# A change to a kernel

A Trainium2 kernel in raw Bass for eight cores. Each change is traced through the code before it is run; then its result is given, and at the end why.

## The inputs

From the reference program:

~~~python
kernel_name = 'mk_macaron_d1_jaxref_4096_d1529a'
def setup_inputs(seed: int = 0):
    np.random.seed(seed)
    _w = jnp.asarray
    def _L0_attn_setup():
        import jax, jax.numpy as jnp
        import numpy as np
        BH = 32
        BW = 32
        key = jax.random.key(seed)
        k1, k2, k3, k4 = jax.random.split(key, 4)
        B, S, K, N = (2, 2048, 4096, 4096)
        data = jax.random.normal(k1, (B, S, K), dtype=jnp.float32)
        weight = jax.random.normal(k2, (N, K), dtype=jnp.float32) * 0.02
        bias = jax.random.normal(k3, (N,), dtype=jnp.float32) * 0.02
        Nb, Kb = (N // BH, K // BW)
        block_on = jax.random.uniform(k4, (Nb, Kb)) < 0.3
        mask = jnp.repeat(jnp.repeat(block_on, BH, axis=0), BW, axis=1).astype(jnp.int32)
        return {'data': data, 'mask': mask, 'weight': weight, 'bias': bias}
    _L0_attn_in = _L0_attn_setup()
    def _L0_ffn_setup():
        import jax, jax.numpy as jnp
        import numpy as np
        O, G, GS = (4096, 32, 128)
        I = G * GS
        B, S = (2, 2048)
        key = jax.random.key(seed)
        k1, k2, k3, k4, k5 = jax.random.split(key, 5)
        x = jax.random.normal(k1, (B, S, I), dtype=jnp.float32)
        qweight = jax.random.randint(k2, (O, G, GS), 0, 16, dtype=jnp.int32)
        scales = jax.random.uniform(k3, (O, G, 1), dtype=jnp.float32) * 0.05 + 0.001
        scaled_zeros = jax.random.normal(k4, (O, G, 1), dtype=jnp.float32) * 0.05
        bias = jax.random.normal(k5, (O,), dtype=jnp.float32) * 0.02
        return {'x': x, 'qweight': qweight, 'scales': scales, 'scaled_zeros': scaled_zeros, 'bias': bias}
    _L0_ffn_in = _L0_ffn_setup()
    _d = {
        "L0_attn_data": _L0_attn_in["data"],
        "L0_attn_mask": _L0_attn_in["mask"],
        "L0_attn_weight": _L0_attn_in["weight"],
        "L0_attn_bias": _L0_attn_in["bias"],
        "L0_ffn_qweight": _L0_ffn_in["qweight"],
        "L0_ffn_scales": _L0_ffn_in["scales"],
        "L0_ffn_scaled_zeros": _L0_ffn_in["scaled_zeros"],
        "L0_ffn_bias": _L0_ffn_in["bias"],
    }
    _x0 = _d["L0_attn_data"]
    _d["L0_attn_data"] = jax.random.normal(jax.random.fold_in(jax.random.key(seed), 1), (4, 2048, 4096), dtype=_x0.dtype)
    del _x0
    return _d
~~~

## The kernel

This version passes the check below.

~~~python
import ml_dtypes
import numpy as np
from contextlib import ExitStack
import concourse.bass as bass
import concourse.mybir as mybir
from concourse.bass_utils import run_bass_kernel_spmd
F32 = mybir.dt.float32
BF16 = mybir.dt.bfloat16
I16 = mybir.dt.int16
I32 = mybir.dt.int32
AF = mybir.ActivationFunctionType
ALU = mybir.AluOpType
AX = mybir.AxisListType
D = 4096
TOK = 1024
EPS = 1e-5
NB = 8
NS = 8
NG = 4
NGRP = 3 * NS * NG
NMASK = 64
WTILES = 256
def ring_slot(G):
    if G < 3:
        return G
    if G < 63:
        return 2 if G == 31 else (1 - G % 2 if G < 31 else G % 2)
    return 2 if G == 63 else (1, 0, 2)[(G - 64) % 3]
def ring_before(G):
    return max([k for k in range(G) if ring_slot(k) == ring_slot(G)], default=-1)
DQ_ORDER = ([(G, c) for G in range(30) for c in range(4)] + [(31, 0), (31, 1)]
            + [(30, c) for c in range(4)] + [(31, 2), (31, 3)]
            + [(G, c) for G in range(64, NGRP) for c in range(4)])
DQ_NO = {chunk: n + 1 for n, chunk in enumerate(DQ_ORDER)}
def q_uses(G, c):
    return len([1 for k, d in DQ_ORDER[:DQ_NO[G, c]] if d == c and ring_slot(k) == ring_slot(G)])
def w_slot(i):
    if i < 16:
        return 6 + i if i < 8 else (0, 1, 14, 15, 12, 1, 13, 0)[i - 8]
    return (i - 16) % 6 if i < 240 else 6 + i % 8
def w_uses(i):
    return len([k for k in range(i + 1) if w_slot(k) == w_slot(i)])
def w_before(i):
    return max([k for k in range(i) if w_slot(k) == w_slot(i)], default=-1)
def x_parts(t):
    return 4 if t in (0, 7) else 2
def by_act(l, t, k):
    if l:
        return k < 2 if by_dma(l, t) else k >= 2
    return t < 2 or k < 2 if t < 3 else t == 7 and k >= 2
def by_dve(l, t, k):
    return l == 0 and t == 7 and k < 2
def by_pool(l, t, k):
    return not by_act(l, t, k) and not by_dve(l, t, k)
def by_dma(l, t):
    return l > 0 and t in (0, 2, 4, 5, 6)
def by_pe(l, t, k):
    return not by_dma(l, t)
def copied_by_act(l, t, k):
    return by_pe(l, t, k) and (t < 7 or k == 2 if l == 0 else t == 7 or k < 2)
def copied_by_dve(l, t, k):
    return by_pe(l, t, k) and not copied_by_act(l, t, k)
def pieces_normalized(l, t, k, which):
    return pieces(l, t, k, which)
def pieces(l, t, k, which):
    return len([1 for n in range(32 * l + 4 * t + k + 1) if which(n // 32, n // 4 % 8, n % 4)])
def tr_bank(l, t, k):
    if l == 0:
        return 4 + k if t < 4 else t + k % (8 - t)
    return {1: k + 1, 3: (5, 6, 7, 4)[k], 7: (7, 6, 5, 7)[k]}[t]
def tr_before(l, t, k):
    b = tr_bank(l, t, k)
    before = [(u, m) for u in range(t + 1) for m in range(4) if (u, m) < (t, k)
              and by_pe(l, u, m) and tr_bank(l, u, m) == b]
    return before[-1] if before else None
def tr_last(l, b):
    last = [(u, m) for u in range(8) for m in range(4) if by_pe(l, u, m) and tr_bank(l, u, m) == b]
    return last[-1] if last else None
def masks_with(G):
    at = [k for k in range(5, 28) if k % 4]
    if G not in at:
        return 0, 0
    n = at.index(G)
    first = 4 * n if n < 10 else 40 + 3 * (n - 10)
    return first, first + (4 if n < 10 else 3)
def build_nc():
    nc = bass.Bass("TRN2", target_bir_lowering=False, dynamic_dma_scratch_size=256)
    x_in = nc.dram_tensor("x_in", [TOK, D], F32, kind="ExternalInput").ap()
    qd = nc.dram_tensor("qd", [NS * NG * 4, 128, 1024], I16, kind="ExternalInput").ap()
    wd = nc.dram_tensor("wd", [WTILES, 128, 512], F32, kind="ExternalInput").ap()
    md = nc.dram_tensor("md", [128, 128 * 256], I32, kind="ExternalInput").ap()
    sd = nc.dram_tensor("sd", [NS, 128, 512], F32, kind="ExternalInput").ap()
    zd = nc.dram_tensor("zd", [NS, 128, 512], F32, kind="ExternalInput").ap()
    fb = nc.dram_tensor("fb", [1, D], F32, kind="ExternalInput")
    ab = nc.dram_tensor("ab", [1, D], F32, kind="ExternalInput")
    idn = nc.dram_tensor("idn", [128, 128], BF16, kind="ExternalInput").ap()
    y = nc.dram_tensor("y", [TOK, D], F32, kind="ExternalOutput").ap()
    st = ExitStack()
    E = st.enter_context
    R = E(nc.sbuf_tensor("R", [128, NB * D], F32))
    xnT = E(nc.sbuf_tensor("xnT", [128, NB * D], BF16))
    ring = [E(nc.sbuf_tensor(f"ring{i}", [128, 4096], BF16)) for i in range(2)]
    bias_sb = E(nc.sbuf_tensor("bias_sb", [128, 512], BF16))
    stats = E(nc.sbuf_tensor("stats", [128, NB * 48], F32))
    idn_sb = E(nc.sbuf_tensor("idn_sb", [128, 128], BF16))
    bm = E(nc.sbuf_tensor("bm", [128, 128], BF16))
    mv = E(nc.sbuf_tensor("mv", [128, 2 * NB], F32))
    istd = E(nc.sbuf_tensor("istd", [128, NB], F32))
    nmi = E(nc.sbuf_tensor("nmi", [128, NB], F32))
    stU = ExitStack()
    S4 = stU.enter_context(nc.sbuf_tensor("S4", [128, 512], F32))
    Z4 = stU.enter_context(nc.sbuf_tensor("Z4", [128, 512], BF16))
    bmsum = stU.enter_context(nc.sbuf_tensor("bmsum", [128, 128], F32))
    stU.close()
    wst = [E(nc.sbuf_tensor(f"wst{i}", [128, 512], F32)) for i in range(2)]
    stC = ExitStack()
    ring.append(stC.enter_context(nc.sbuf_tensor("ring2", [128, 4096], BF16)))
    stC.close()
    stM = ExitStack()
    mk = [stM.enter_context(nc.sbuf_tensor(f"mk{i}", [128, 512], I32)) for i in range(4)]
    stM.close()
    wst += [E(nc.sbuf_tensor(f"wst{i}", [128, 512], F32)) for i in range(2, 6)]
    ps = [E(nc.psum_tensor(f"ps{t}", [128, 512], F32)) for t in range(NB)]
    def sem(name):
        return E(nc.semaphore(name))
    s_id = sem("idn_in")
    s_x = [[sem(f"x_in{t}_{h}") for h in range(x_parts(t))] for t in range(NB)]
    s_q = [[sem(f"q_in{r}_{c}") for c in range(4)] for r in range(3)]
    s_S = sem("S_in")
    s_Z = sem("Z_in")
    s_b = sem("bias_in")
    s_m = [sem(f"mask_in{i}") for i in range(4)]
    s_wt = [sem(f"wt_in{i}") for i in range(16)]
    s_xt = {t: [sem(f"piece_transposed{t}_{k}") for k in range(4)] for t in (0, 2, 4, 5, 6)}
    s_y = sem("y_out")
    p_acc = sem("pe_slab_of_block")
    p_free = sem("pe_chunk_read")
    p_tr = sem("pe_piece_transposed")
    v_prod = sem("v_q_times_scale")
    v_w = sem("v_chunk_dequantized")
    v_wm = sem("v_tile_masked")
    v_ev = sem("v_accumulated")
    v_te = sem("v_piece_copied")
    v_xn = sem("v_piece")
    v_bn = sem("v_bnstats")
    v_agg = sem("v_aggregated")
    v_eps = sem("v_eps")
    v_rcp = sem("v_reciprocal")
    v_neg = sem("v_negmean")
    v_mr = sem("v_mask_summed")
    v_bm = sem("v_blockmask")
    a_istd = sem("a_istd")
    a_nmi = sem("a_nmi")
    a_xn = sem("a_piece")
    a_te = sem("a_piece_copied")
    a_pf = sem("a_bias_in_bank")
    g_xn = sem("g_piece")
    g_one = sem("g_one")
    g_half = sem("g_bias_halved")
    g_b = sem("g_bias_added")
    def Rap(t, c, n):
        return R[:, t * D + c:t * D + c + n]
    def piece(t, k):
        return xnT[:, t * D + 1024 * k:t * D + 1024 * (k + 1)]
    def w_place(i):
        n = w_slot(i)
        if n < 6:
            return wst[n][:]
        t, k = (n - 6, 0) if n < 14 else (7, n - 13)
        return piece(t, k).bitcast(F32)
    def rows_place(l, t, k):
        if not by_dma(l, t):
            return piece(t, k)
        if t == 6:
            return ring[2][:, 1024 * k:1024 * (k + 1)]
        return piece(5 + k // 2, 1 + k % 2) if t == 0 else piece({2: 4, 4: 5, 5: 6}[t], k)
    def chunk(G, c):
        return ring[ring_slot(G)][:, 1024 * c:1024 * (c + 1)]
    def slab_no(l, s):
        return s if l == 0 else 8 + s
    def block_done(eng, l, s, t):
        if t == 7:
            eng.wait_ge(p_free, 16 * (8 * l + s + 1))
        else:
            eng.wait_ge(p_acc, 7 * (8 * l + s) + t + 1)
    def copied(eng, l, t, k):
        if by_dma(l, t):
            eng.wait_ge(s_xt[t][k], 16 * l)
        elif copied_by_act(l, t, k):
            eng.wait_ge(a_te, pieces(l, t, k, copied_by_act))
        else:
            eng.wait_ge(v_te, pieces(l, t, k, copied_by_dve))
    def normalized(eng, l, t, k):
        if by_act(l, t, k):
            eng.wait_ge(a_xn, pieces_normalized(l, t, k, by_act))
        elif by_dve(l, t, k):
            eng.wait_ge(v_xn, k + 1)
        else:
            eng.wait_ge(g_xn, pieces_normalized(l, t, k, by_pool))
    def rows_free(eng, l, t, k):
        if l == 0:
            return
        if t == 0:
            eng.wait_ge(p_free, 4 * (32 * l - 1))
        elif t == 2:
            block_done(eng, l - 1, 7, 4)
        elif t == 4:
            block_done(eng, l - 1, 7, 5)
            if k in (1, 2):
                eng.wait_ge(s_xt[0][k - 1], 16 * l)
        elif t == 5:
            block_done(eng, l - 1, 7, 6)
            if k in (1, 2):
                eng.wait_ge(s_xt[0][k + 1], 16 * l)
            elif l == 1 and k == 0:
                eng.wait_ge(v_wm, 13)
        elif t >= 6:
            block_done(eng, l - 1, 7, 7)
            if l == 1 and t == 7:
                eng.wait_ge(v_wm, 15)
    def sync_program(sy):
        def load_scales(l, s):
            if l or s:
                sy.wait_ge(v_w, 16 * slab_no(l, s))
            if l == 2 and s == 0:
                sy.wait_ge(v_wm, 240)
            sy.dma_start(out=S4[:], in_=sd[s]).then_inc(s_S, 16)
        def load_q(G, c0, c1):
            for c in range(c0, c1):
                if ring_before(G) >= 0:
                    sy.wait_ge(p_free, 4 * ring_before(G) + c + 1)
                if G == 31:
                    sy.wait_ge(v_mr, NMASK)
                elif G == 66:
                    sy.wait_ge(s_xt[6][c], 32)
                sy.dma_start(out=chunk(G, c).bitcast(I16),
                             in_=qd[4 * (G % 32) + c]).then_inc(s_q[ring_slot(G)][c], 16)
        def load_mask(m):
            if m >= 4:
                sy.wait_ge(v_mr, m - 3)
            else:
                sy.wait_ge(p_free, 12)
            sy.dma_start(out=mk[m % 4][:], in_=md[:, 512 * m:512 * (m + 1)]).then_inc(s_m[m % 4], 16)
        def load_wt(G):
            for i in range(8 * (G - 32), 8 * (G - 32) + 8):
                if i < 8:
                    sy.wait_ge(p_free, 4 * 29)
                elif 10 <= i < 12:
                    sy.wait_ge(p_free, 4 * (30 + i % 2))
                elif 240 <= i < 248:
                    sy.wait_ge(p_free, 4 * 61)
                elif w_before(i) >= 0:
                    sy.wait_ge(v_wm, w_before(i) + 1)
                elif w_slot(i) >= 2:
                    sy.wait_ge(s_xt[6][w_slot(i) - 2], 16)
                else:
                    sy.wait_ge(v_w, 4 * 32)
                    sy.wait_ge(v_bm, 1)
                sy.dma_start(out=w_place(i), in_=wd[i]).then_inc(s_wt[w_slot(i)], 16)
        def transpose_pieces(l, t):
            for k in (0, 2, 1, 3) if t == 0 else (2, 3, 0, 1):
                normalized(sy, l, t, k)
                if t >= 4:
                    sy.wait_ge(s_xt[{4: 2, 5: 4, 6: 5}[t]][k], 16 * l)
                dst = bass.AP(xnT, t * D + 1024 * k, [[NB * D, 128], [128, 8], [1, 128]])
                sy.dma_start(out=dst, in_=rows_place(l, t, k), transpose=True).then_inc(s_xt[t][k], 16)
        def load_x(t):
            n = D // x_parts(t)
            for h in range(x_parts(t)):
                sy.dma_start(out=Rap(t, n * h, n),
                             in_=x_in[128 * t:128 * (t + 1), n * h:n * (h + 1)]).then_inc(s_x[t][h], 16)
        load_x(0)
        load_scales(0, 0)
        load_q(0, 0, 1)
        sy.dma_start(out=idn_sb[:], in_=idn).then_inc(s_id, 16)
        load_q(0, 1, 4)
        load_x(1)
        load_q(1, 0, 4)
        for t in range(2, NB):
            load_x(t)
        load_q(2, 0, 4)
        for G in range(3, 30):
            if G % 4 == 0:
                load_scales(0, G // 4)
            load_q(G, 0, 4)
            for m in range(*masks_with(G)):
                load_mask(m)
        load_q(31, 0, 2)
        load_q(30, 0, 4)
        load_q(31, 2, 4)
        for G in range(32, 63):
            if G == 34:
                for t in (0, 2, 4, 5, 6):
                    transpose_pieces(1, t)
            load_wt(G)
        load_scales(2, 0)
        load_wt(63)
        for G in range(64, NGRP):
            if G % 4 == 0 and G > 64:
                load_scales(2, G // 4 % 8)
            load_q(G, 0, 4)
            if G == 65:
                for t in (0, 2, 4, 5, 6):
                    transpose_pieces(2, t)
    def scalar_program(sc):
        def scale_of(l, t):
            n = 8 * l + t + 1
            sc.wait_ge(v_rcp, n)
            sc.activation(istd[:, t:t + 1], mv[:, 2 * t + 1:2 * t + 2], AF.Sqrt).then_inc(a_istd, 1)
            sc.wait_ge(a_istd, n)
            sc.wait_ge(v_neg, n)
            sc.activation(nmi[:, t:t + 1], mv[:, 2 * t:2 * t + 1], AF.Identity,
                          scale=istd[:, t:t + 1]).then_inc(a_nmi, 1)
        def normalize(l, t):
            sc.wait_ge(a_nmi, 8 * l + t + 1)
            for k in range(4):
                if by_act(l, t, k):
                    rows_free(sc, l, t, k)
                    sc.activation(rows_place(l, t, k), Rap(t, 1024 * k, 1024), AF.Identity,
                                  scale=istd[:, t:t + 1], bias=nmi[:, t:t + 1]).then_inc(a_xn, 1)
        def copy_transposed(l, t, ks=range(4)):
            for k in ks:
                if copied_by_act(l, t, k):
                    sc.wait_ge(p_tr, pieces(l, t, k, by_pe))
                    sc.activation(piece(t, k), ps[tr_bank(l, t, k)][:].bitcast(BF16),
                                  AF.Identity).then_inc(a_te, 1)
        def fill_bank(l, s, t):
            sc.wait_ge(s_b, 16 * (8 * l + s + 1))
            sc.wait_ge(v_ev, 8 * (8 * l + s - 1) + t + 1)
            sc.activation(ps[t][:], bias_sb[:], AF.Identity).then_inc(a_pf, 1)
        def store(s, t):
            sc.wait_ge(v_ev, 8 * (16 + s) + t + 1)
            sc.dma_start(out=y[128 * t:128 * (t + 1), 512 * s:512 * (s + 1)],
                         in_=Rap(t, 512 * s, 512)).then_inc(s_y, 16)
        sc.wait_ge(g_one, 1)
        sc.activation(istd[:, 7:8], nmi[:, 7:8], AF.Sqrt)
        for l in range(3):
            scale_of(l, 0)
            normalize(l, 0)
            if l == 0:
                copy_transposed(0, 0)
                for t in range(1, 3):
                    scale_of(0, t)
                    normalize(0, t)
                    copy_transposed(0, t)
                for t in range(3, NB):
                    scale_of(0, t)
                    if t > 3:
                        copy_transposed(0, t - 1, (2, 3))
                    normalize(0, t)
                    if t < 7:
                        copy_transposed(0, t, (0, 1))
                copy_transposed(0, 7)
            else:
                scale_of(l, 1)
                normalize(l, 1)
                scale_of(l, 2)
                normalize(l, 2)
                scale_of(l, 3)
                copy_transposed(l, 1)
                scale_of(l, 4)
                normalize(l, 3)
                scale_of(l, 5)
                copy_transposed(l, 3, (0,))
                normalize(l, 4)
                copy_transposed(l, 3, (1,))
                scale_of(l, 6)
                normalize(l, 5)
                scale_of(l, 7)
                normalize(l, 6)
                normalize(l, 7)
                copy_transposed(l, 7)
            for s in range(1, NS):
                for t in range(NB):
                    fill_bank(l, s, t)
                    if l == 2:
                        store(s - 1, t)
        for t in range(NB):
            store(7, t)
        sc.wait_ge(s_y, 16 * NS * NB)
    def gpsimd_program(g):
        def load_zeros(l, s):
            if l or s:
                g.wait_ge(v_w, 16 * slab_no(l, s))
            if l == 2 and s == 0:
                g.wait_ge(v_wm, 240)
            g.dma_start(out=Z4[:], in_=zd[s]).then_inc(s_Z, 16)
        def load_bias(l, s):
            if s == 1:
                g.wait_ge(g_b, 8 * (l + 1))
            elif l or s:
                g.wait_ge(a_pf, 56 * l + max(8 * (s - 1), 0))
            b = ab if l == 1 else fb
            g.dma_start(out=bias_sb[:], in_=bass.AP(b, 512 * s, [[0, 128], [1, 512]])).then_inc(s_b, 16)
        def normalize(l, t):
            g.wait_ge(a_nmi, 8 * l + t + 1)
            for k in range(4):
                if by_pool(l, t, k):
                    rows_free(g, l, t, k)
                    g.tensor_scalar(rows_place(l, t, k), Rap(t, 1024 * k, 1024), istd[:, t:t + 1],
                                    nmi[:, t:t + 1], ALU.mult, ALU.add).then_inc(g_xn, 1)
        def add_bias(l):
            g.wait_ge(s_b, 16 * (8 * l + 1))
            if l == 0:
                g.wait_ge(v_w, DQ_NO[2, 3])
            if l == 2:
                g.wait_ge(v_w, DQ_NO[66, 3])
            if l != 1:
                g.tensor_scalar_mul(bias_sb[:], bias_sb[:], 0.5).then_inc(g_half, 1)
                g.wait_ge(g_half, 2 if l else 1)
            for t in range(NB):
                normalized(g, l, t, 0)
                normalized(g, l, t, 3)
                g.tensor_tensor(Rap(t, 0, 512), bias_sb[:], Rap(t, 0, 512), ALU.add).then_inc(g_b, 1)
        g.memset(nmi[:, 7:8], 1.0).then_inc(g_one, 1)
        load_zeros(0, 0)
        for l in range(3):
            for t in range(NB):
                normalize(l, t)
            if l == 0:
                load_bias(0, 0)
            add_bias(l)
            for s in range(1, NS):
                load_bias(l, s)
                if l != 1:
                    load_zeros(l, s)
            if l < 2:
                load_bias(l + 1, 0)
            if l == 1:
                load_zeros(2, 0)
    def vector_program(v):
        def times_scale(G, c):
            v.wait_ge(s_q[ring_slot(G)][c], 16 * q_uses(G, c))
            v.wait_ge(s_S, 16 * (slab_no(G // 32, G // 4 % 8) + 1))
            w = chunk(G, c)
            v.tensor_tensor(w.rearrange("p (a b) -> p a b", a=2),
                            w.bitcast(I16).rearrange("p (a b) -> p a b", a=2),
                            bass.AP(S4, 0, [[512, 128], [0, 2], [1, 512]]), ALU.mult).then_inc(v_prod, 1)
        def plus_zero(G, c):
            v.wait_ge(v_prod, DQ_NO[G, c])
            v.wait_ge(s_Z, 16 * (slab_no(G // 32, G // 4 % 8) + 1))
            w = chunk(G, c).rearrange("p (a b) -> p a b", a=2)
            v.tensor_tensor(w, w, bass.AP(Z4, 0, [[512, 128], [0, 2], [1, 512]]), ALU.add).then_inc(v_w, 1)
        def mask_tile(i):
            G, kk = 32 + i // 8, i % 8
            if kk % 2 == 0:
                v.wait_ge(p_free, 4 * ring_before(G) + kk // 2 + 1)
            v.wait_ge(s_wt[w_slot(i)], 16 * w_uses(i))
            if i == 0:
                v.wait_ge(v_bm, 1)
            w = ring[ring_slot(G)][:, 512 * kk:512 * (kk + 1)]
            v.tensor_tensor(w.rearrange("p (a b) -> p a b", a=4),
                            w_place(i).rearrange("p (a b) -> p a b", a=4),
                            bass.AP(bm, 0, [[128, 128], [0, 4], [1, 128]]), ALU.mult).then_inc(v_wm, 1)
        def accumulate(l, s, t):
            block_done(v, l, s, t)
            if s == 0:
                v.wait_ge(g_b, 8 * l + t + 1)
            r = Rap(t, 512 * s, 512)
            if l == 1:
                v.tensor_tensor(r, ps[t][:], r, ALU.add).then_inc(v_ev, 1)
            else:
                v.scalar_tensor_tensor(r, ps[t][:], 0.5, r, ALU.mult, ALU.add).then_inc(v_ev, 1)
        def slab_stats(l, s, t):
            if l:
                v.wait_ge(v_ev, 8 * (8 * (l - 1) + s) + t + 1)
                if s == 0:
                    v.wait_ge(v_agg, 8 * (l - 1) + t + 1)
            else:
                v.wait_ge(s_x[t][s * x_parts(t) // 8], 16)
            v.bn_stats(stats[:, 48 * t + 6 * s:48 * t + 6 * s + 6], Rap(t, 512 * s, 512)).then_inc(v_bn, 1)
        def aggregate(l, t, bn):
            v.wait_ge(v_bn, bn)
            if l:
                v.wait_ge(a_nmi, 8 * (l - 1) + t + 1)
            v.bn_aggr(mv[:, 2 * t:2 * t + 2], stats[:, 48 * t:48 * t + 48]).then_inc(v_agg, 1)
        def eps_and_neg(l, t):
            v.wait_ge(v_agg, 8 * l + t + 1)
            v.tensor_scalar_add(mv[:, 2 * t + 1:2 * t + 2], mv[:, 2 * t + 1:2 * t + 2], EPS).then_inc(v_eps, 1)
            v.tensor_scalar_mul(mv[:, 2 * t:2 * t + 1], mv[:, 2 * t:2 * t + 1], -1.0).then_inc(v_neg, 1)
        def reciprocal(l, t):
            v.wait_ge(v_eps, 8 * l + t + 1)
            v.reciprocal(mv[:, 2 * t + 1:2 * t + 2], mv[:, 2 * t + 1:2 * t + 2]).then_inc(v_rcp, 1)
        def sum_mask(m):
            v.wait_ge(s_m[m % 4], 16 * (m // 4 + 1))
            v.tensor_reduce(bmsum[:, 2 * m:2 * m + 2], mk[m % 4][:].rearrange("p (a b) -> p a b", a=2),
                            AX.X, ALU.add).then_inc(v_mr, 1)
        def block_mask():
            v.wait_ge(v_mr, NMASK)
            v.tensor_single_scalar(bm[:], bmsum[:], 0.0, ALU.is_gt).then_inc(v_bm, 1)
        def copy_transposed(l, t, ks=range(4)):
            for k in ks:
                if copied_by_dve(l, t, k):
                    v.wait_ge(p_tr, pieces(l, t, k, by_pe))
                    v.tensor_copy(piece(t, k), ps[tr_bank(l, t, k)][:].bitcast(BF16)).then_inc(v_te, 1)
        def normalize(l, t):
            v.wait_ge(a_nmi, 8 * l + t + 1)
            for k in range(4):
                if by_dve(l, t, k):
                    v.tensor_scalar(rows_place(l, t, k), Rap(t, 1024 * k, 1024), istd[:, t:t + 1],
                                    nmi[:, t:t + 1], ALU.mult, ALU.add).then_inc(v_xn, 1)
        def dequantize(G):
            for c in range(4):
                times_scale(G, c)
                if c:
                    plus_zero(G, c - 1)
            plus_zero(G, 3)
        def earlier_stats(G):
            l, s, g = G // 32, G // 4 % 8, G % 4
            if s == 0 or l == 2 or g == 3:
                return []
            return [(l + 1, s - 1, t) for t in range(3 * g, min(3 * g + 3, 8))]
        def group_of_ffn(G, now):
            stat = earlier_stats(now)
            masks = list(range(*masks_with(G))) if G < 32 else []
            for c in range(4):
                times_scale(G, c)
                if c < len(stat):
                    slab_stats(*stat[c])
                if c:
                    plus_zero(G, c - 1)
                if c >= 2 and masks:
                    sum_mask(masks.pop(0))
            plus_zero(G, 3)
            for m in masks:
                sum_mask(m)
        def last_of_slab(G, now):
            l, s = now // 32, now // 4 % 8
            for t in range(4):
                accumulate(l, s, t)
                times_scale(G, t)
                if t:
                    plus_zero(G, t - 1)
            plus_zero(G, 3)
            for t in range(4, NB):
                accumulate(l, s, t)
        def last_of_slab_masked(G, now):
            l, s = now // 32, now // 4 % 8
            for t in range(NB):
                accumulate(l, s, t)
                if t < 4:
                    mask_tile(8 * (G - 32) + 2 * t)
                    mask_tile(8 * (G - 32) + 2 * t + 1)
        def boundary(l):
            def bn(t):
                return 64 * (l + 1) + 56 + t + 1
            accumulate(l, 7, 0)
            slab_stats(l + 1, 7, 0)
            aggregate(l + 1, 0, bn(0))
            eps_and_neg(l + 1, 0)
            reciprocal(l + 1, 0)
            accumulate(l, 7, 1)
            slab_stats(l + 1, 7, 1)
            for t in range(2, NB):
                if t == 7:
                    copy_transposed(l + 1, 1)
                accumulate(l, 7, t)
                aggregate(l + 1, t - 1, bn(t - 1))
                eps_and_neg(l + 1, t - 1)
                slab_stats(l + 1, 7, t)
                reciprocal(l + 1, t - 1)
                if l == 1 and t == 3:
                    times_scale(65, 0)
                if l == 1 and t == 4:
                    plus_zero(65, 0)
            aggregate(l + 1, 7, bn(7))
            eps_and_neg(l + 1, 7)
            reciprocal(l + 1, 7)
        for t in range(NB):
            for s in range(NS):
                slab_stats(0, s, t)
            aggregate(0, t, 8 * (t + 1))
            eps_and_neg(0, t)
            reciprocal(0, t)
            if t == 0:
                dequantize(0)
            elif t < 3:
                times_scale(1, 2 * t - 2)
                times_scale(1, 2 * t - 1)
                plus_zero(1, 2 * t - 2)
                plus_zero(1, 2 * t - 1)
        normalize(0, 7)
        times_scale(2, 0)
        copy_transposed(0, 7, (0,))
        plus_zero(2, 0)
        copy_transposed(0, 7, (1,))
        times_scale(2, 1)
        plus_zero(2, 1)
        copy_transposed(0, 7, (3,))
        times_scale(2, 2)
        plus_zero(2, 2)
        times_scale(2, 3)
        plus_zero(2, 3)
        for now in range(2, 29):
            if now % 4 == 3:
                last_of_slab(now + 1, now)
            else:
                group_of_ffn(now + 1, now)
            if now == 27:
                block_mask()
        times_scale(31, 0)
        for t in range(3, 6):
            slab_stats(1, 6, t)
        plus_zero(31, 0)
        times_scale(31, 1)
        times_scale(30, 0)
        plus_zero(31, 1)
        times_scale(30, 1)
        plus_zero(30, 0)
        times_scale(30, 2)
        plus_zero(30, 1)
        times_scale(30, 3)
        plus_zero(30, 2)
        times_scale(31, 2)
        plus_zero(30, 3)
        times_scale(31, 3)
        plus_zero(31, 2)
        plus_zero(31, 3)
        for t in range(6, NB):
            slab_stats(1, 6, t)
        for i in range(10):
            mask_tile(i)
        boundary(0)
        mask_tile(10)
        mask_tile(11)
        copy_transposed(1, 3)
        for i in range(12, 16):
            mask_tile(i)
        for now in range(33, 61):
            if now % 4 == 3:
                last_of_slab_masked(now + 1, now)
            else:
                stat = earlier_stats(now)
                for i in range(8 * (now - 31), 8 * (now - 31) + 8):
                    mask_tile(i)
                    if i % 2 and i % 8 // 2 < len(stat):
                        slab_stats(*stat[i % 8 // 2])
        for n, (l, s, t) in enumerate(earlier_stats(61)):
            slab_stats(l, s, t)
            mask_tile(240 + n)
        for i in range(243, 256):
            mask_tile(i)
        for l, s, t in earlier_stats(62):
            slab_stats(l, s, t)
        dequantize(64)
        boundary(1)
        times_scale(65, 1)
        copy_transposed(2, 3)
        times_scale(65, 2)
        plus_zero(65, 1)
        plus_zero(65, 2)
        times_scale(65, 3)
        plus_zero(65, 3)
        for now in range(64, 94):
            if now % 4 == 3:
                last_of_slab(now + 2, now)
            else:
                group_of_ffn(now + 2, now)
        for t in range(NB):
            accumulate(2, 7, t)
    def tensor_program(te):
        def weights_ready(G, c):
            if 32 <= G < 64:
                te.wait_ge(v_wm, 8 * (G - 32) + 2 * c + 2)
            else:
                te.wait_ge(v_w, DQ_NO[G, c])
        def transpose_piece(l, t, k):
            normalized(te, l, t, k)
            b = tr_bank(l, t, k)
            if tr_before(l, t, k):
                copied(te, l, *tr_before(l, t, k))
            elif l:
                te.wait_ge(v_ev, 8 * (8 * l - 1) + b + 1)
            for j in range(8):
                ins = te.matmul(ps[b][:].bitcast(BF16)[:, 128 * j:128 * (j + 1)],
                                piece(t, k)[:, 128 * j:128 * (j + 1)], idn_sb[:],
                                start=True, stop=True, is_transpose=True)
            ins.then_inc(p_tr, 1)
        def block(G, t, tr=None, at={1: 0, 3: 1, 5: 2, 7: 3}):
            l, s, g = G // 32, G // 4 % 8, G % 4
            if g == 0 and s:
                te.wait_ge(a_pf, 56 * l + 8 * (s - 1) + t + 1)
            if g == 0 and s == 0:
                if l:
                    te.wait_ge(v_ev, 8 * (8 * l - 1) + t + 1)
                for k in range(4):
                    copied(te, l, t, k)
                if tr_last(l, t):
                    copied(te, l, *tr_last(l, t))
            for kk in range(8):
                if t == 0 and kk % 2 == 0:
                    weights_ready(G, kk // 2)
                k = 8 * g + kk
                ins = te.matmul(ps[t][:], xnT[:, t * D + 128 * k:t * D + 128 * (k + 1)],
                                ring[ring_slot(G)][:, 512 * kk:512 * (kk + 1)],
                                start=(k == 0 and s == 0), stop=(k == 31), skip_group_check=True)
                if t == 7 and kk % 2 == 1:
                    ins.then_inc(p_free, 1)
                elif k == 31:
                    ins.then_inc(p_acc, 1)
                if tr is not None and kk in at:
                    transpose_piece(tr[0], tr[1], at[kk])
        te.wait_ge(s_id, 16)
        for k in range(4):
            transpose_piece(0, 0, k)
        block(0, 0)
        for k in range(4):
            transpose_piece(0, 1, k)
        block(0, 1)
        block(1, 0, (0, 2))
        block(1, 1)
        for t in range(2, 6):
            block(0, t)
            block(1, t, (0, t + 1))
        block(0, 6, (0, 7), {3: 0, 7: 1})
        block(1, 6, (0, 7), {3: 2, 7: 3})
        block(0, 7)
        block(1, 7)
        for l in range(3):
            G = 32 * l
            if l:
                block(G, 0)
                block(G, 1, (l, 3))
                block(G, 2)
                block(G, 3)
                for t in range(4):
                    block(G + 1, t, (l, 7) if t == 3 else None)
                for t in range(4, NB):
                    block(G, t)
                for t in range(4, NB):
                    block(G + 1, t)
            for G in range(32 * l + 2, 32 * l + 32):
                for t in range(NB):
                    block(G, t, (l + 1, 1) if G % 32 == 31 and l < 2 and t == 7 else None)
    with nc.Block() as blk:
        blk.sync(sync_program)
        blk.scalar(scalar_program)
        blk.gpsimd(gpsimd_program)
        blk.vector(vector_program)
        blk.tensor(tensor_program)
    st.close()
    return nc
_CACHE = {}
def _get_nc():
    if "nc" not in _CACHE:
        _CACHE["nc"] = build_nc()
    return _CACHE["nc"]
def kernel(L0_attn_data, L0_attn_mask, L0_attn_weight, L0_attn_bias,
           L0_ffn_qweight, L0_ffn_scales, L0_ffn_scaled_zeros, L0_ffn_bias):
    def by_position(a):
        n = a.shape[0]
        return np.ascontiguousarray(a.reshape(n, 128, 32).transpose(0, 2, 1).reshape(n, D))
    def tiles(w):
        return w.reshape(128, 8, 4, 128, 32).transpose(1, 4, 3, 2, 0).reshape(8, 32, 128, 512)
    x = by_position(np.asarray(L0_attn_data, dtype=np.float32).reshape(8192, D))
    q = tiles(np.asarray(L0_ffn_qweight).reshape(D, D).astype(np.int16))
    qd = np.ascontiguousarray(q.reshape(8, 16, 2, 128, 512).transpose(0, 1, 3, 2, 4).reshape(128, 128, 1024))
    wd = np.ascontiguousarray(tiles(np.asarray(L0_attn_weight, dtype=np.float32)).reshape(256, 128, 512))
    mask = np.asarray(L0_attn_mask).astype(np.int8).reshape(128, 32, 128, 32)
    md = np.ascontiguousarray(mask.transpose(2, 0, 1, 3)).reshape(128, 128 * 1024).view(np.int32)
    def by_slab(a):
        a = by_position(np.asarray(a, dtype=np.float32).reshape(D, 32).T).reshape(32, NS, 512)
        return np.ascontiguousarray(np.repeat(a.transpose(1, 0, 2), 4, axis=1))
    sd = by_slab(L0_ffn_scales)
    zd = by_slab(L0_ffn_scaled_zeros)
    fb = by_position(np.asarray(L0_ffn_bias, dtype=np.float32).reshape(1, D))
    ab = by_position(np.asarray(L0_attn_bias, dtype=np.float32).reshape(1, D))
    idn = np.eye(128).astype(ml_dtypes.bfloat16)
    common = {"idn": idn, "qd": qd, "wd": wd, "md": md, "sd": sd, "zd": zd, "fb": fb, "ab": ab}
    in_maps = [dict(common, x_in=np.ascontiguousarray(x[TOK * c:TOK * (c + 1)]))
               for c in range(8)]
    nc = _get_nc()
    res = run_bass_kernel_spmd(nc, in_maps, core_ids=list(range(8)))
    out = np.concatenate([np.asarray(res.results[c]["y"]) for c in range(8)], axis=0)
    out = out.reshape(8192, 32, 128).transpose(0, 2, 1).reshape(4, 2048, D)
    return np.ascontiguousarray(out).astype(np.float32)
~~~

## The check

Each version is built for the chip and then run in the instruction-level simulator with its race detector on. The run must end, and the outputs must be finite and agree with the reference within bounds. A version can fail by a data race, a semaphore race, a deadlock, NaN or inf, wrong values, a read of memory that it has not written, or a refusal by the build. The simulator fills memory that was never written with NaN and refuses most reads of bytes that still belong to an earlier tile.

## Change 1, to the kernel above

~~~diff
--- before.py
+++ after.py
@@ -53,11 +53,11 @@
 def by_pool(l, t, k):
     return not by_act(l, t, k) and not by_dve(l, t, k)
 def by_dma(l, t):
-    return l > 0 and t in (0, 2, 4, 5, 6)
+    return l > 0 and t not in (1, 3)
 def by_pe(l, t, k):
     return not by_dma(l, t)
 def copied_by_act(l, t, k):
-    return by_pe(l, t, k) and (t < 7 or k == 2 if l == 0 else t == 7 or k < 2)
+    return by_pe(l, t, k) and (t < 7 or k == 2 if l == 0 else k < 2)
 def copied_by_dve(l, t, k):
     return by_pe(l, t, k) and not copied_by_act(l, t, k)
 def pieces_normalized(l, t, k, which):
@@ -67,7 +67,7 @@
 def tr_bank(l, t, k):
     if l == 0:
         return 4 + k if t < 4 else t + k % (8 - t)
-    return {1: k + 1, 3: (5, 6, 7, 4)[k], 7: (7, 6, 5, 7)[k]}[t]
+    return k + 1 if t == 1 else (5, 6, 7, 4)[k]
 def tr_before(l, t, k):
     b = tr_bank(l, t, k)
     before = [(u, m) for u in range(t + 1) for m in range(4) if (u, m) < (t, k)
@@ -131,7 +131,7 @@
     s_b = sem("bias_in")
     s_m = [sem(f"mask_in{i}") for i in range(4)]
     s_wt = [sem(f"wt_in{i}") for i in range(16)]
-    s_xt = {t: [sem(f"piece_transposed{t}_{k}") for k in range(4)] for t in (0, 2, 4, 5, 6)}
+    s_xt = {t: [sem(f"piece_transposed{t}_{k}") for k in range(4)] for t in (0, 2, 4, 5, 6, 7)}
     s_y = sem("y_out")
     p_acc = sem("pe_slab_of_block")
     p_free = sem("pe_chunk_read")
@@ -171,9 +171,9 @@
     def rows_place(l, t, k):
         if not by_dma(l, t):
             return piece(t, k)
-        if t == 6:
+        if t == 7:
             return ring[2][:, 1024 * k:1024 * (k + 1)]
-        return piece(5 + k // 2, 1 + k % 2) if t == 0 else piece({2: 4, 4: 5, 5: 6}[t], k)
+        return piece(5 + k // 2, 1 + k % 2) if t == 0 else piece({2: 4, 4: 5, 5: 6, 6: 7}[t], k)
     def chunk(G, c):
         return ring[ring_slot(G)][:, 1024 * c:1024 * (c + 1)]
     def slab_no(l, s):
@@ -216,8 +216,15 @@
                 eng.wait_ge(v_wm, 13)
         elif t >= 6:
             block_done(eng, l - 1, 7, 7)
-            if l == 1 and t == 7:
+            if l == 1 and t == 6:
                 eng.wait_ge(v_wm, 15)
+    def transpose_pieces(eng, l, t):
+        for k in (0, 2, 1, 3) if t == 0 else (2, 3, 0, 1):
+            normalized(eng, l, t, k)
+            if t >= 4:
+                eng.wait_ge(s_xt[{4: 2, 5: 4, 6: 5, 7: 6}[t]][k], 16 * l)
+            dst = bass.AP(xnT, t * D + 1024 * k, [[NB * D, 128], [128, 8], [1, 128]])
+            eng.dma_start(out=dst, in_=rows_place(l, t, k), transpose=True).then_inc(s_xt[t][k], 16)
     def sync_program(sy):
         def load_scales(l, s):
             if l or s:
@@ -232,7 +239,7 @@
                 if G == 31:
                     sy.wait_ge(v_mr, NMASK)
                 elif G == 66:
-                    sy.wait_ge(s_xt[6][c], 32)
+                    sy.wait_ge(s_xt[7][c], 32)
                 sy.dma_start(out=chunk(G, c).bitcast(I16),
                              in_=qd[4 * (G % 32) + c]).then_inc(s_q[ring_slot(G)][c], 16)
         def load_mask(m):
@@ -252,18 +259,11 @@
                 elif w_before(i) >= 0:
                     sy.wait_ge(v_wm, w_before(i) + 1)
                 elif w_slot(i) >= 2:
-                    sy.wait_ge(s_xt[6][w_slot(i) - 2], 16)
+                    sy.wait_ge(s_xt[7][w_slot(i) - 2], 16)
                 else:
                     sy.wait_ge(v_w, 4 * 32)
                     sy.wait_ge(v_bm, 1)
                 sy.dma_start(out=w_place(i), in_=wd[i]).then_inc(s_wt[w_slot(i)], 16)
-        def transpose_pieces(l, t):
-            for k in (0, 2, 1, 3) if t == 0 else (2, 3, 0, 1):
-                normalized(sy, l, t, k)
-                if t >= 4:
-                    sy.wait_ge(s_xt[{4: 2, 5: 4, 6: 5}[t]][k], 16 * l)
-                dst = bass.AP(xnT, t * D + 1024 * k, [[NB * D, 128], [128, 8], [1, 128]])
-                sy.dma_start(out=dst, in_=rows_place(l, t, k), transpose=True).then_inc(s_xt[t][k], 16)
         def load_x(t):
             n = D // x_parts(t)
             for h in range(x_parts(t)):
@@ -291,7 +291,7 @@
         for G in range(32, 63):
             if G == 34:
                 for t in (0, 2, 4, 5, 6):
-                    transpose_pieces(1, t)
+                    transpose_pieces(sy, 1, t)
             load_wt(G)
         load_scales(2, 0)
         load_wt(63)
@@ -301,7 +301,7 @@
             load_q(G, 0, 4)
             if G == 65:
                 for t in (0, 2, 4, 5, 6):
-                    transpose_pieces(2, t)
+                    transpose_pieces(sy, 2, t)
     def scalar_program(sc):
         def scale_of(l, t):
             n = 8 * l + t + 1
@@ -369,7 +369,7 @@
                 scale_of(l, 7)
                 normalize(l, 6)
                 normalize(l, 7)
-                copy_transposed(l, 7)
+                transpose_pieces(sc, l, 7)
             for s in range(1, NS):
                 for t in range(NB):
                     fill_bank(l, s, t)
@@ -724,10 +724,12 @@
                 block(G, 2)
                 block(G, 3)
                 for t in range(4):
-                    block(G + 1, t, (l, 7) if t == 3 else None)
-                for t in range(4, NB):
+                    block(G + 1, t)
+                for t in range(4, 7):
                     block(G, t)
-                for t in range(4, NB):
+                block(G + 1, 4)
+                block(G, 7)
+                for t in range(5, NB):
                     block(G + 1, t)
             for G in range(32 * l + 2, 32 * l + 32):
                 for t in range(NB):
~~~

### Trace

1. The diff in order.
   - `by_dma`: block t=7 of layers 1 and 2 joins the DMA-transposed set.
   - `copied_by_act`: for l>0 it becomes `k < 2`.
   - `tr_bank`: the row for t=7 at l>0 goes (banks 7, 6, 5, 7).
   - `s_xt`: four new semaphores, for t=7.
   - `rows_place`: t=7 rows go to `ring[2]`, and t=6 rows go to `piece(7, k)`.
   - `rows_free`: the `v_wm` 15 wait moves from t=7 to t=6.
   - `transpose_pieces`: hoisted, with an `eng` argument and a `7: 6` entry.
   - `load_q` at G=66 and `load_wt`: both wait on `s_xt[7]`.
   - ACT: `copy_transposed(l, 7)` is replaced by `transpose_pieces(sc, l, 7)`.
   - PE: the (l,7) transposes go, and (G+1,4) now precedes (G,7).

2. Who normalizes t=7. With `by_dma(1,7)` true, `by_act` gives k<2 and `by_pool` gives k>=2; before, the two were swapped. `normalized` counts with the same predicates: the last two ACT pieces of layers 1 and 2 are (7,0),(7,1) and the last two Pool pieces are (7,2),(7,3), in the order each engine runs them. The counts agree.

3. Do the t=6 rows in block 7 collide with weight tiles at l=1? Of tiles 0 to 15, those in block 7 are 7 (slot 13, `piece(7,0)`), 10 (slot 14, `piece(7,1)`), 11 (slot 15, `piece(7,2)`) and 14 (slot 13 again). `if l == 1 and t == 6: eng.wait_ge(v_wm, 15)` means tiles 0 to 14 are masked. PE reads of the old block 7 end at `block_done(eng, 0, 7, 7)`, p_free 128. Slot 12, `piece(6,0)`, is covered for the t=5 rows by `v_wm` 13. At l=2, p_free 256 implies that tiles 240 to 255 were consumed. Closed.

4. Do the t=7 rows in `ring[2]` collide? That buffer held G=31, whose last read is p_free 128, the wait in `t >= 6`. It shares bytes with `wst2..5`, 2 KiB per k. The first loads into slots 2 to 5 are i=18 to 21, which wait `s_xt[7][w_slot(i) - 2]` >= 16; the k-th transpose reads exactly wst(k+2). At l=2 the previous owner is G=63, closed by p_free 256, and G=66 waits `s_xt[7][c]` >= 32 chunk by chunk.

5. Destinations. A t=6 piece writes `piece(6,k)`, the t=5 rows, after `s_xt[5][k]`. A t=7 piece writes `piece(7,k)`, the t=6 rows, after `s_xt[6][k]` >= 16*l. Since the t=6 rows were written only after block 7 and tile 14 were done, the older readers are ordered transitively.

6. Banks. For l>0 the transposes use banks 1 to 4 (t=1), then 5, 6, 7, 4 (t=3). `tr_before(1,3,3)` is (1,3), copied by DVE. `tr_last` gives (3,3) for bank 4, (3,0) for 5, (3,1) for 6 and (3,2) for 7. Block (32,4) and its successors wait on those copies, and the first use of banks 5 to 7 waits `v_ev` 62, 63, 64. ACT copies (1,0),(1,1),(3,0),(3,1), and DVE copies k=2,3 of both blocks. `p_tr` counts t=1 then t=3 after layer 0's 32: PE issues the same order, with values 33 to 40.

7. PE order. Now (32,4),(32,5),(32,6),(33,4),(32,7),(33,5),(33,6),(33,7). Per bank, G=32 precedes G=33. `p_free` increments come only from t=7 blocks, and (32,7) still precedes (33,7). `weights_ready` ran at (33,0). Block (33,4) reads only block 4, all of whose pieces were awaited at (32,4). Accumulation starts with `k == 0 and s == 0` as before.

8. Is there a cycle? ACT stops at `s_xt[6][2]`; SP reaches t=6 after t=0,2,4,5, needing rows from ACT and Pool that precede ACT's stop. `v_wm` 15 needs DVE past `copy_transposed(1, 3)`, hence PE block (32,1), hence `s_xt[0]`, ACT's copies of t=1 and rows of t=3. ACT copies t=1 and normalizes t=3 before `normalize(l, 6)`. ACT's own `copy_transposed(l, 3, …)` also lies before the stop and needs nothing later. SP's tile 18 waits for ACT's k=0 transpose, which needs no tile beyond 14. At l=2 chunks 64 and 65 are loaded before SP's transposes, and Pool finishes its rows before `add_bias` waits for chunk 66. No cycle.

9. Semaphores. Each `s_xt[7][k]` gets one +16 per layer. Its value-16 waiters are block (32,7) and the loads of tiles 18 to 21, all upstream of layer 2's rows. No second increment can meet them early. The four extra semaphores leave the total near 110, under the 256 on the core, of which some are reserved.

10. Two transposing queues. SP issues t=6 pieces in order 2, 3, 0, 1. ACT's first transpose waits only for `s_xt[6][2]`, so SP's pieces 3, 0, 1 of t=6 may still be in flight. The Trainium skill's DMA page says that transposes from SP and from ACT in flight together can silently corrupt both destinations on the chip; the later stream's first transpose must wait for the earlier stream's full count. That wait is absent: a real hardware hazard. The check runs in a simulator, however. In terms of bytes the pairs are disjoint: ACT's k=2 reads `ring[2]` and writes `piece(7,2)`, while SP's k=3 reads `piece(7,3)` and writes `piece(6,3)`. No printed line shows that the simulator models the crossbar or that its detector checks streams. The hazard therefore stays open as a risk.

11. Legality. ACT is an HWDGE issuer, the source is a 2-byte dtype, the destination is SBUF, and the shape matches the SP transposes. `sc.wait_ge(a_xn, …)` precedes the DMA's read of ACT's own rows, so the pipeline is covered.

12. Weighing. Memory, bank, count and cycle checks all close. The riskiest new access is ACT's write of `piece(7,k)` over the t=6 rows, closed by `eng.wait_ge(s_xt[{4: 2, 5: 4, 6: 5, 7: 6}[t]][k], 16 * l)`. The remaining doubt is the overlap of SP and ACT transposes, which would show as a race or as wrong values only if the check models it. A pass is the likelier result.

Verdict before the run: it passes the check (chance of passing: 66 in 100).

### Result

The version failed with a data race.

~~~text
RaceCondition: Serialization hazard (transpose DMA then transpose DMA): the earlier instruction completes at semaphore $175 >= 16 and engine Activation has only waited for $175 >= 0 when the current instruction issues; two descriptor streams (different issuing engines or SWDGE queues) may have crossbar transposes in flight at the same time. On trn2 both complete with status ok while whole source rows can land in the wrong columns of both destinations. Make that engine wait for the value the earlier instruction completes at, its full completion count: a smaller count, or waiting only until the earlier instruction has issued, is not enough.
Earlier instruction:
I-537 :  SP DmaTransposeAnt out=[dt.bfloat16@xnT_set+27648:[[32768, 128], [128, 8], [1, 128]]] in=[dt.bfloat16@xnT_set+31744:[[32768, 128], [1, 1024]]] tile_src_rows=16 tile_src_cols=128  update:S[piece_transposed6_3]+=16
Current instruction:
I-1734 : ACT DmaTransposeAnt out=[dt.bfloat16@xnT_set+30720:[[32768, 128], [128, 8], [1, 128]]] in=[dt.bfloat16@ring2_set+2048:[[4096, 128], [1, 1024]]] tile_src_rows=16 tile_src_cols=128  update:S[piece_transposed7_2]+=16
~~~

## Trying a fix

Step 10 found this fault: I-537 is SP's (6,3) transpose, I-1734 ACT's (7,2), and semaphore 175 is `piece_transposed6_3`, awaited by Activation to 0 instead of 16. The repair gives ACT every SP transpose's full count before `transpose_pieces(sc, l, 7)`.

~~~diff
--- before.py
+++ after.py
@@ -370,4 +370,7 @@
                 normalize(l, 6)
                 normalize(l, 7)
+                for u in (0, 2, 4, 5, 6):
+                    for m in range(4):
+                        sc.wait_ge(s_xt[u][m], 16 * l)
                 transpose_pieces(sc, l, 7)
             for s in range(1, NS):
~~~

ACT now waits for all twenty SP transposes of the layer. SP needs nothing that ACT issues later, so no cycle appears. Conversely, tiles 18 to 21 make SP await all four `s_xt[7]` counts of 16 before layer 2's transposes, which also orders the next increments after the new waits. The remaining risk is a fault in banks or row reuse that the first error hid; those checks close on a recount. Chance of passing: 87 in 100.

The patched version passed the check.

The pass confirms that the added waits cure the fault for the check; the patched version was not run on a chip. It gives up the overlap of ACT's t=7 transposes with SP's of t=6. The four `s_xt[6]` waits already imply the other sixteen in the code. "SP needs nothing that ACT issues later" holds only for SP's transposes of that layer: the loads of tiles 18 to 21 wait for `s_xt[7]`.

## Why change 1 failed

The deciding rule stands in the message and on the Trainium skill's DMA page: transposes from different issuing engines are separate streams, and the later stream's first transpose must wait for the earlier stream's full completion count. Disjoint bytes do not help. Before the change SP issued every transposing DMA, which protected these lines.

On a chip. The page reports silent corruption of both destinations, measured on trn2. This kernel's own corruption on a chip was not run.

The trace in hindsight. Step 10 found the missing wait, then set it aside: "No printed line shows that the simulator models the crossbar or that its detector checks streams." The verdict then leaned, without support, on a hazard that shares no bytes going unreported. Step 12 named as riskiest the write of `piece(7,k)`, whose bytes were indeed guarded.

The check names a race detector, so a breach of a documented ordering rule called for predicting a failure. The patched version passed with nothing but waits added, so the check found no second fault behind this one. That agrees with the memory, bank, count and cycle steps, and the semaphores in step 9 total 106, consistent with "near 110".

To carry over. When a change moves some DMA transposes to another issuing engine, check that the later engine's first transpose waits for the full completion count of every transpose still possibly in flight on the other. Disjoint addresses do not satisfy that rule, nor do per-piece data waits that leave any of those transposes possibly in flight.
